# A change to a kernel

A Trainium2 kernel in raw Bass. Each change is traced through the code before it is run; then its result is given, and at the end why.

## The inputs

From the reference program:

~~~python
kernel_name = 'mk_conv_attn_hybrid_d2_conv_nchw128_r2_6cfd5d'
~~~

The reference program's inputs, by name, type and shape:

~~~text
x: float32 [2, 64, 32, 32]
L0_conv_Wq: float32 [64, 64]
L0_conv_bq: float32 [64]
L0_conv_Wk: float32 [64, 64]
L0_conv_bk: float32 [64]
L0_conv_Wv: float32 [64, 64]
L0_conv_bv: float32 [64]
L0_conv_Wo: float32 [64, 64]
L0_conv_bo: float32 [64]
L0_conv_gn_w: float32 [64]
L0_conv_gn_b: float32 [64]
L1_attn_v_matrix: float32 [4, 8, 1, 64, 64]
L1_attn_q_matrix: float32 [4, 8, 1, 64, 64]
L1_ffn_router_w: float32 [64, 8]
L1_ffn_router_b: float32 [8]
L1_ffn_expert_w: float32 [8, 64, 64]
L1_ffn_expert_b: float32 [8, 64]
~~~

## The kernel

This version passes the check below. Parts that the changes do not touch are left out, as marked.

~~~python
from contextlib import ExitStack
from concourse import mybir
ALU = mybir.AluOpType
ACT = mybir.ActivationFunctionType
AX_X = mybir.AxisListType.X
AX_XY = mybir.AxisListType.XY
AX_XYZ = mybir.AxisListType.XYZ
F32 = mybir.dt.float32
F32R = mybir.dt.float32r
BF16 = mybir.dt.bfloat16
U32 = mybir.dt.uint32
P = 128
B = 2
C = 64
N = 1024
H = 8
DH = C // H
NH = 512
HALVES = N // NH
TT = N // P
# ... lines 21 to 29 left out
E = 8
# ... lines 31 to 38 left out
HEAD_AT = 64
# ... lines 40 to 66 left out
ATTN_T_BANKS = (6, 0, 4)
ST_BANKS = (4, 5, 6)
WIDE_BANKS = (0, 4, 2)
WIDE_SMALL = 6
# ... lines 71 to 91 stand in the diff
            return ctx.enter_context(nc.sbuf_tensor(name, shape, dt))
        def sem(name):
            return ctx.enter_context(nc.semaphore(name))
        parts_dram = nc.dram_tensor("parts_scratch", (B, SPLIT, P, N), F32, kind="Internal").ap()
        psum = ctx.enter_context(nc.psum_tensor("psum", [P, 8, 512], F32))
        cen2 = psum[:, 2:6, :].rearrange("p a (h n) -> p (a h) n", h=2)
        x_sb = sb("x_sb", [P, N])
# ... lines 99 to 105 left out
        wo_sb = sb("wo_sb", [P, P])
        cols_sb = sb("cols_sb", [P, 4])
        bv_sb = sb("bv_sb", [P, P])
        vt_sb = sb("vt_sb", [P, LAYERS, 2, NHEAD // 2 * C])
# ... lines 110 to 116 stand in the diff
        ident, centre, neg_avg, avg, off_avg, ident_n = (consts_sb[:, i, :] for i in range(6))
        weight_sb = sb("weight_sb", [P, E])
        cbf_sb = sb("cbf_sb", [P, 1 + E // 2, P], BF16)
        ident_bf = cbf_sb[:, 0, :]
        select = cbf_sb[:, 1:, :]
        early = sb("early", [P, 8 * N])
        part = [early[:, 2 * s * N:2 * (s + 1) * N].rearrange("p (b n) -> p b n", b=B) for s in range(SPLIT)]
        rest = early[:, 4 * N:6 * N].rearrange("p (b n) -> p b n", b=B)
        rep_part = early[:, 6 * N:8 * N].rearrange("p (i n) -> p i n", n=NH)
        rep_q1 = sb("rep_q1", [P, NH])
        warm = sb("warm", [P, 2])
        qop = sb("qop", [P, B * PP, N], F32R)
        kop = sb("kop", [P, B * PP, N], F32R)
        v_aug = sb("v_aug", [P, TT, B, H, VW])
        half_max = sb("half_max", [P, 2, HALVES, 2 * HT])
# ... lines 132 to 135 left out
        max_row = sb("max_row", [SPLIT * 2 * HT, 2, P])
        probs = sb("probs", [P, P_RING, 2, NH])
        o_sb = sb("o_sb", [P, 2, QB])
        o_tok = sb("o_tok", [P, TOKEN_RING, HT * 2, DH + 1])
# ... lines 140 to 146 stand in the diff
        spare = probs[:].rearrange("p u j n -> p (u j n)").rearrange("p (a n) -> p a n", n=N)
        t1, z_t, t2 = (spare[:, i, :] for i in range(1, 4))
        gate_copy = spare[:, 4, :].rearrange("p (i n) -> p i n", n=NH)
        z, sq = (spare[:, i, :].rearrange("p (t c) -> p t c", c=P) for i in (6, 7))
        attn_t = sb("attn_t", [P, N])
        fill = attn_t[0:SPLIT, :].rearrange("p (v n) -> p v n", v=2)
        bn = sb("bn", [P, N // QB, 6])
# ... lines 154 to 156 left out
        rstd = sb("rstd", [P, TT * B])
# ... lines 158 to 167 left out
        cen_rw = sb("cen_rw", [P, P + B * E])
        lg = sb("lg", [P, TT * B, E])
        lg2 = sb("lg2", [P, TT * B, E])
        m1 = sb("m1", [P, TT * B])
        m2 = sb("m2", [P, TT * B])
        cand = sb("cand", [P, TT * B, E])
        pick = sb("pick", [P, TT * B])
        hot1 = sb("hot1", [P, TT * B, E])
        hot2 = sb("hot2", [P, TT * B, E])
        dlt = sb("dlt", [P, TT * B])
        ed = sb("ed", [P, TT * B])
        gate1 = sb("gate1", [P, TT * B])
        gates = sb("gates", [P, TT * B, E])
# ... lines 181 to 188 stand in the diff
            "slot_full slot_free st_full st_done rden_ready normed late_rows_full late_row_in late_t_full late_normed last_full last_normed attn_t_full attn_t_copied pv_done o_copied out_written pool_chain max_split "
# ... lines 190 to 197 stand in the diff
        parts_out = [sem(f"parts_out{b}") for b in range(B)]
        def max_jobs(g):
            start = LEAD + TOGETHER * (g + sum(e < g for e in CATCH_UP))
            return [v for v in range(start, start + TOGETHER * (1 + (g in CATCH_UP))) if v < UNITS]
        def rep_rows(tile, w, i):
            return tile[:, w, HEAD_AT * i:HEAD_AT * i + TOP_ROW].rearrange("p (r d) -> p r d", d=DH)
        def head_weights(w, i):
            return (wqk_sb[:, 0:1, :].rearrange("p o (d v) -> p o d v", d=DH)[:, :, :, w * H + i]
                    .broadcast_to([P, COMBOS, DH]))
        def head_units(w, i):
            return (ident.rearrange("p (o d v) -> p o d v", o=1, d=DH)[:, :, :, w * H + i]
                    .broadcast_to([P, COMBOS, DH]))
# ... lines 210 to 272 left out
        def _(sp):
# ... lines 274 to 289 left out
            def store_parts(b):
                sp.wait_ge(S[f"parts{b}"], HALVES)
                for s in range(SPLIT):
                    sp.dma_start(parts_dram[b, s, :, :], part[s][:, b, :]).then_inc(parts_out[b], 16)
            def operands(slot):
                b, pp = divmod(slot, PP)
                sp.wait_ge(parts_out[b], 16 * SPLIT)
                rows = parts_dram[b].rearrange("s (d v) n -> (s d) v n", d=DH)
                for i in range(2):
                    q, k = 2 * pp + i, H + 2 * pp + i
                    for op, v, at, first, size in ((qop, q, 0, 0, 2 * DH), (kop, k, 0, 0, 2 * DH),
                                                   (qop, q, 2 * DH, 0, 2 * DH), (kop, k, 2 * DH, DH, DH),
                                                   (kop, k, 3 * DH, 0, DH)):
                        to = HEAD_AT * i + at
                        sp.dma_start(op[to:to + size, slot, :].bitcast(F32),
                                     rows[first:first + size, v, :]).then_inc(ops_in[slot], 16)
            def max_rows(i):
                b, pp, qh = BLOCKS[i]
                sp.wait_ge(S["st_done"], st_index["max_t", i, 0] + 1)
# ... lines 309 to 321 left out
            sp.dma_start(consts_sb[:, 1:, :], consts[:, P:6 * P].rearrange("p (a n) -> p a n", n=P)).then_inc(S["in_rest"], 16)
            sp.dma_start(cbf_sb[:, 0, :], cbf[:, 0:P]).then_inc(S["in_c"], 16)
# ... lines 324 to 331 left out
            for at, source in ((weight_sb[:], consts[:, 6 * P:6 * P + E]), (cen_rw[:, 0:P], consts[:, P:2 * P]),
                               (rw_sb[:], router), (wo_sb[:], wo), (expw_sb[:], expw),
                               (rb_sb[:], rb_row),
                               (eye2_sb[:], consts[:, 6 * P + E:])):
                sp.dma_start(at, source).then_inc(S["in_rest"], 16)
            max_rows(8)
# ... lines 338 to 348 stand in the diff
            for i in range(10, LAST):
                max_rows(i)
            for n, (first, end) in enumerate(OUT_PIECES):
                sp.wait_ge(S["out_done"], n + 1)
                sp.dma_start(out[:, first:end], res[:, first:end]).then_inc(S["out_written"], 16)
            sp.wait_ge(S["out_written"], 16 * len(OUT_PIECES))
        @block.tensor
        def _(pe):
            pe.wait_ge(S["idle_ready"], 1)
            for _ in range(FIRST_IDLE):
                nc.tensor.matmul(psum[:, ST_BANKS[0], 0:P], idle[:, 0:P], idle[:],
                                 start=True, stop=True, skip_group_check=True)
# ... lines 361 to 380 left out
            def half_queries_and_keys(hf, c):
                return nc.tensor.matmul(psum[:, 4 + hf, c * QB:(c + 1) * QB], wqk_sb[:, 0, :],
                                        x_sb[:, hf * NH + c * QB:hf * NH + (c + 1) * QB], start=True, stop=True,
                                        skip_group_check=True)
# ... lines 385 to 517 left out
            def keep_warm(n, bank):
                for _ in range(n):
                    nc.tensor.matmul(psum[:, bank, 0:WARM_COLS], ident_bf, cbf_sb[:, 1:1 + WARM_COLS // P, :],
                                     start=True, stop=True, skip_group_check=True)
            def project(i):
# ... lines 523 to 531 left out
                nc.tensor.matmul(psum[:, PROJ_BANKS[i], 0:(end - first) * P], wo_sb[:],
                                 attn_t[:, first * P:end * P], start=True, stop=True,
                                 skip_group_check=True).then_inc(S["proj_full"], 1)
# ... lines 535 to 652 left out
            def image(b):
                return slice(b * C, (b + 1) * C)
# ... lines 655 to 699 left out
            for c in range(2):
                for b in range(B):
                    last = nc.tensor.matmul(psum[image(b), c, :], tt_f[image(b), :], z_t[image(b), c * NH:(c + 1) * NH],
                                            start=True, stop=True, skip_group_check=True)
                last.then_inc(S["attn2_full"], 1)
            pe.wait_ge(S["crw_ready"], 1)
            for i in range(4):
                pe.wait_ge(S["t2_ready"], i // 2 + 1 if i < 3 else 3)
                for t in range(QUARTER * i, QUARTER * (i + 1)):
# ... lines 709 to 741 stand in the diff
                elif r >= 0:
                    pe.wait_ge(S["gb_copied"], BY_POOL.index(r) + 1)
            def gates_over_rows(i):
                c, b, k = MOE[i]
# ... lines 746 to 756 stand in the diff
                        if r in BY_DVE:
                            pe.wait_ge(S["scaled_dve"], BY_DVE.index(r) + 1)
                        else:
# ... lines 760 to 767 stand in the diff
                    for i in range(pair, pair + B):
# ... lines 769 to 783 stand in the diff
            pool.wait_ge(S["pool_chain"], 1)
            nc.gpsimd.memset(v_aug[:, 0:TT // 2, :, :, :], 0.0).then_inc(S["pool_chain"], 1)
            pool.wait_ge(S["in_eye"], 16)
            for i in range(2):
                nc.gpsimd.tensor_copy(rep_rows(eye_rep, 0, i), head_units(0, i)).then_inc(S["eye_rep_ready"], 1)
            nc.gpsimd.tensor_copy(ident_r[:], ident).then_inc(S["ident_r_ready"], 1)
# ... lines 790 to 795 left out
            def pad(b):
                slots = slice(1, PP) if b == 0 else slice(PP, B * PP)
                for n, op in enumerate((qop, kop)):
# ... lines 799 to 801 left out
            for hf in range(HALVES):
                at = slice(hf * NH, (hf + 1) * NH)
                pool.wait_ge(S["parts0_in"], 2 * (hf + 1))
                nc.gpsimd.tensor_tensor(part[1][:, 0, at].bitcast(F32R), rest[:, 0, at], part[0][:, 0, at],
                                        ALU.subtract).then_inc(S["parts0"], 1)
            pool.wait_ge(S["rep_act"], len(CHUNKS) + 1)
            nc.gpsimd.tensor_tensor(qop[:, 0, NH:], rep_q1[:], rep_part[:, BY_POOL_CHUNK, :], ALU.add).then_inc(S["rep_pool"], 1)
            chain = [3]
            def link(ins):
                chain[0] += 1
                ins.then_inc(S["pool_chain"], 1)
                pool.wait_ge(S["pool_chain"], chain[0])
            split_done = {}
            def split(first, parts, rest_, last_inc):
                link(nc.gpsimd.tensor_copy(parts[0], first))
                link(nc.gpsimd.tensor_tensor(rest_, first, parts[0], ALU.subtract))
                link(nc.gpsimd.tensor_copy(parts[1], rest_))
                nc.gpsimd.tensor_tensor(parts[2], rest_, parts[1], ALU.subtract).then_inc(S[last_inc], 1)
                split_done[last_inc] = split_done.get(last_inc, 0) + 1
                pool.wait_ge(S[last_inc], split_done[last_inc])
            def normalize(blk):
# ... lines 823 to 825 left out
                nc.gpsimd.tensor_tensor(dst.rearrange("p t (h d) -> p t h d", h=2),
                                        o_tok[:, blk % TOKEN_RING, :, 0:DH].rearrange("p (t h) d -> p t h d", h=2),
                                        rden[:, blk % TOKEN_RING, :, :].rearrange("p t (h o) -> p t h o", o=1)
                                        .broadcast_to([P, HT, 2, DH]), ALU.mult).then_inc(S["normed"], 1)
            for blk in range(len(BLOCKS)):
# ... lines 831 to 835 left out
                if blk < DIRECT or blk == LAST:
# ... lines 837 to 841 left out
                    link(nc.gpsimd.tensor_copy(top, value))
                    nc.gpsimd.tensor_tensor(wide[:, :, :, TOP_ROW + 1:TOP_ROW + 2], value, top.bitcast(F32),
                                            ALU.subtract).then_inc(S["max_split"], 1)
                else:
# ... lines 846 to 849 left out
                    link(nc.gpsimd.tensor_copy(top.bitcast(F32R), value))
                    nc.gpsimd.tensor_tensor(low.bitcast(F32R), value, top, ALU.subtract).then_inc(S["max_split"], 1)
                pool.wait_ge(S["max_split"], blk + 1)
                if blk == 0:
# ... lines 854 to 856 left out
                    nc.gpsimd.tensor_tensor(v_at, v_at,
                                            bv_sb[:].rearrange("p (o h d) -> p o h d", o=1, d=DH).broadcast_to([P, TT, B * H, DH]),
                                            ALU.add).then_inc(S["v_ready"], 1)
# ... lines 860 to 866 stand in the diff
                    at = slice(hf * NH, (hf + 1) * NH)
                    pool.wait_ge(S["st_done"], st_index["qk", hf, 0] + 1)
                    link(nc.gpsimd.tensor_copy(part[0][:, 1, at].bitcast(F32R), rest[:, 1, at]))
                    nc.gpsimd.tensor_tensor(part[1][:, 1, at].bitcast(F32R), rest[:, 1, at], part[0][:, 1, at],
                                            ALU.subtract).then_inc(S["parts1"], 1)
                    pool.wait_ge(S["parts1"], hf + 1)
                    if hf == HALVES - 1:
                        pad(1)
                if blk == 11:
# ... lines 876 to 883 stand in the diff
                if i >= SCALED:
                    pool.wait_ge(S["moe_done"], i - SCALED + 1)
                if n == 0:
                    pool.wait_ge(S["yt_ready"], 4)
                nc.gpsimd.tensor_tensor(scaled[:, i % SCALED, :], gate_copy[:, n % 2, :],
                                        yt2[:, b, c * NH:(c + 1) * NH], ALU.mult).then_inc(S["scaled_pool"], 1)
                pool.wait_ge(S["scaled_pool"], n + 1)
        @block.scalar
        def _(act):
            act.dma_start(wqk_sb[:, 0, :], wqk[:, 0, :]).then_inc(S["in_w"], 16)
            act.wait_ge(S["warm"], 1)
            nc.scalar.activation(warm[:, 1:2], warm[:, 0:1], ACT.Exp).then_inc(S["warm"], 1)
            act.wait_ge(S["w_rep_zero"], 1)
            act.wait_ge(S["in_w"], 16)
            for i in range(2):
                nc.scalar.activation(rep_rows(w_rep, 1, i), head_weights(1, i), ACT.Copy).then_inc(S["k_rep_ready"], 1)
            def first_part(i, first, end):
                what, hf = CHUNKS[i]
                w = int(what == "k")
                nc.scalar.activation(rep_part[:, i, first:end].bitcast(F32R), psum[:, 4 + i, first:end], ACT.Identity,
                                     bias=rep_cols[:, 4 + w:5 + w], scale=rep_cols[:, 2 + w:3 + w]).then_inc(S["rep_act"], 1)
# ... lines 905 to 924 left out
            for hf in range(2):
                act.wait_ge(S["v_full"], hf + 1)
                nc.scalar.activation(v_aug[:, 4 * hf:4 * hf + 4, :, :, 0:DH].rearrange("p t b h d -> p t (b h) d"),
                                     psum[:, 6 + hf, :].rearrange("p (t h d) -> p t h d", t=4, d=DH),
                                     ACT.Copy).then_inc(S["v_out"], 1)
            def copy_output(blk):
# ... lines 931 to 935 left out
                nc.scalar.activation(o_sb[:, blk % 2, :], psum[:, PV_BANK, 0:QB], ACT.Copy).then_inc(S["o_copied"], 1)
# ... lines 937 to 975 left out
            nc.scalar.activation(attn_t[:, first * P:end * P], psum[:, ATTN_T_BANKS[2], 0:(end - first) * P],
                                 ACT.Copy).then_inc(S["attn_t_by_act"], 1)
            act.wait_ge(S["crw_full"], 1)
            nc.scalar.activation(cen_rw[:, P:], psum[:, 6, 0:B * E], ACT.Copy).then_inc(S["crw_ready"], 1)
            def roots(i, n):
                act.wait_ge(S["var_ready"], i)
                nc.scalar.activation(root[:, 0:n], ssq[:, 0:n], ACT.Abs_reciprocal_sqrt, bias=eps_col[:], scale=1.0 / C).then_inc(S["root_ready"], 1)
# ... lines 983 to 985 left out
            nc.scalar.activation(root[:, 0:1], psum[:, 5, 0:1], ACT.Abs_reciprocal_sqrt, bias=eps_col[:]).then_inc(S["root_ready"], 1)
# ... lines 987 to 992 left out
            for l in range(LAYERS):
                act.wait_ge(S["gv_full"], 2 * l + 1)
                for k in range(0, NHEAD // 2, 2):
                    nc.scalar.activation(gv[:, 0, k:k + 2, :],
                                         psum[:, 7, k * C:(k + 2) * C].rearrange("p (j c) -> p j c", c=C),
                                         ACT.Copy).then_inc(S["gv_act"], 1)
                act.wait_ge(S["tt_full"], l + 1)
                nc.scalar.activation(tt_l[:] if l < LAYERS - 1 else tt_f[:], psum[:, 7, 0:C],
                                     ACT.Copy).then_inc(S["tt_ready"], 1)
                if l < 2:
                    act.wait_ge(S["zt_full"], l + 1)
                    nc.scalar.activation(z_t[:, l * NH:(l + 1) * NH], psum[:, PROJ_BANKS[l], :], ACT.Copy).then_inc(S["zt_ready"], 1)
            for i in range(4):
                act.wait_ge(S["cen2_full"], i + 1)
                at = slice(QUARTER * i, QUARTER * (i + 1))
# ... lines 1008 to 1036 stand in the diff
            chain = [0]
            def link(ins):
                chain[0] += 1
                ins.then_inc(S["dve_chain"], 1)
                dve.wait_ge(S["dve_chain"], chain[0])
# ... lines 1042 to 1063 left out
            V.tensor_reduce(tops[:, 1:2], by_head[:, :, TOP_ROW:SCORE_ROWS], AX_XY, ALU.add).then_inc(S["marks_ready"], 1)
            dve.wait_ge(S["marks_ready"], 3)
            dve.wait_ge(S["small_full"], 1)
            V.tensor_tensor(rep_cols[:, 4:5], psum[:, SMALL_BANK, 0:1], rep_cols[:, 2:3], ALU.mult).then_inc(S["rep_cols_ready"], 1)
            V.scalar_tensor_tensor(out=rep_cols[:, 5:6], in0=psum[:, SMALL_BANK, 1:2], scalar=tops[:, 1:2],
                                   in1=rep_cols[:, 3:4], op0=ALU.add, op1=ALU.mult).then_inc(S["rep_cols_ready"], 1)
            V.tensor_tensor(rep_cols[:, 0:2], psum[:, SMALL_BANK, 0:2], tops[:], ALU.add).then_inc(S["rep_cols_ready"], 1)
            dve.wait_ge(S["rep_full"], 1)
            dve.wait_ge(S["rep_cols_ready"], 1)
            V.tensor_scalar(rep_part[:, 0, 0:QB].bitcast(F32R), psum[:, 4, 0:QB], rep_cols[:, 2:3], rep_cols[:, 4:5],
                            ALU.mult, ALU.add).then_inc(S["rep_part_ready"], 1)
            dve.wait_ge(S["rep_cols_ready"], 3)
            dve.wait_ge(S["rep_part_ready"], 1)
            def second_part(i, first, end):
                what, hf = CHUNKS[i]
                w = int(what == "k")
                V.scalar_tensor_tensor(out=(kop if w else qop)[:, 0, hf * NH + first:hf * NH + end],
                                       in0=psum[:, 4 + i, first:end], scalar=rep_cols[:, w:w + 1],
                                       in1=rep_part[:, i, first:end], op0=ALU.add, op1=ALU.add).then_inc(S["rep_dve"], 1)
# ... lines 1083 to 1172 left out
            def reciprocal_roots(norm):
                link(V.tensor_scalar(var_eps[:], ssq[:], -0.5 / C, -0.5 * EPS, ALU.mult, ALU.add))
                dve.wait_ge(S["root_ready"], norm + 1)
# ... lines 1176 to 1179 left out
            dve.wait_ge(S["root_ready"], 1)
            V.scalar_tensor_tensor(out=w, in0=y0, scalar=-0.5, in1=y0, op0=ALU.mult, op1=ALU.mult).then_inc(S["dve_chain"], 1)
            V.tensor_tensor(h, y0, cols_sb[:, 2:3], ALU.mult).then_inc(S["dve_chain"], 1)
            chain[0] += 2
            dve.wait_ge(S["dve_chain"], chain[0] - 1)
# ... lines 1185 to 1187 left out
            for i in LN1_ORDER:
# ... lines 1189 to 1191 left out
                V.scalar_tensor_tensor(out=t1[:, at], in0=psum[:, PROJ_BANKS[piece], at.start - PIECES[piece][0] * P:at.stop - PIECES[piece][0] * P],
                                       scalar=gain[:], in1=x_sb[:, at], op0=ALU.mult, op1=ALU.add).then_inc(S["t1_ready"], 1)
            def token_rstd(norm):
# ... lines 1195 to 1199 left out
                last.then_inc(S["var_ready"], 1)
                dve.wait_ge(S["var_ready"], norm)
                return reciprocal_roots(norm)
            link(token_rstd(1))
            for i in range(4):
                V.tensor_tensor(z[:, QUARTER * i:QUARTER * (i + 1), :].rearrange("p t (b c) -> p t b c", b=B),
                                psum[:, CEN_BANKS[i], 0:QUARTER * P].rearrange("p (t b c) -> p t b c", b=B, c=C),
                                rstd[:, 4 * i:4 * i + 4].rearrange("p (t b o) -> p t b o", b=B, o=1)
                                .broadcast_to([P, QUARTER, B, C]), ALU.mult).then_inc(S["z_ready"], 1)
            dve.wait_ge(S["gram0_full"], 1)
            V.tensor_copy(gram[:], psum[:, 6, 0:C]).then_inc(S["gram_ready"], 1)
            for l in range(LAYERS):
# ... lines 1212 to 1216 left out
                V.tensor_scalar(w_l[:], psum[:, 4, 0:C], 1.0 / (N * NHEAD), None, ALU.mult).then_inc(S["w_ready"], 1)
# ... lines 1218 to 1222 left out
            for first, size in ((0, NH), (NH, QB), (NH + QB, QB)):
                dve.wait_ge(S["attn2_full"], first // NH + 1)
                V.tensor_tensor(t2[:, first:first + size], psum[:, first // NH, first % NH:first % NH + size],
                                t1[:, first:first + size], ALU.add).then_inc(S["t2_ready"], 1)
# ... lines 1227 to 1290 stand in the diff
                if i >= SCALED:
                    dve.wait_ge(S["moe_done"], i - SCALED + 1)
# ... lines 1293 to 1299 stand in the diff
                                ALU.add).then_inc(S["out_done"], 1)
def kernel(**inputs):
    import numpy as np
# ... lines 1303 to 1311 left out
    x = get["x"].reshape(P, N)
# ... lines 1313 to 1326 left out
    expb = np.zeros((P, P), f32)
    expb[:3 * B * E] = np.tile(diag(get["ffn_expert_b"]), (3, 1))
# ... lines 1329 to 1332 left out
    centre = eye - diag(np.full((C, C), 1.0 / C, f32))
    consts = np.concatenate([eye, centre, -avg, avg, diag(np.ones((C, C), f32)), eye * (N * NHEAD),
                             np.broadcast_to(np.arange(E, 0, -1, dtype=f32), (P, E)), np.tile(np.eye(C, dtype=f32), (B, 1))], 1)
# ... lines 1336 to 1363 left out
~~~

## The check

Each version is built for the chip and then run in the instruction-level simulator with its race detector on. The run must end, and the outputs must be finite and agree with the reference within bounds. A version can fail by a data race, a semaphore race, a deadlock, NaN or inf, wrong values, a read of memory that it has not written, or a refusal by the build. The simulator fills memory that was never written with NaN and refuses most reads of bytes that still belong to an earlier tile.

## Change 1, to the kernel above

~~~diff
--- before.py
+++ after.py
@@ -71,21 +71,22 @@
 PV_BANK = 7
 P_RING = 8
 IN_REST = 10
-IN_GATES = 12
+IN_GATES = 8
 PROJ_BANKS = (1, 3, 2)
 CEN_BANKS = (0, 2, 4, 5)
 QUARTER = N // P // 4
 LN1_ORDER = (2, 3, 0, 1)
 PIECES = ((0, 4), (4, 6), (6, 8))
 YT_BANKS = (6, 7, 0, 1)
-GT_BANKS = (2, 5)
+GT_BANK = 2
 GB_BANKS = (3, 4, 0, 1, 5, 2)
 MOE_BANKS = (6, 7)
 OUT_PIECES = ((0, NH), (NH, NH + QB), (NH + QB, N))
 MOE = [(c, b, k) for c in range(2) for k in range(E // 2) for b in range(B)]
-BY_POOL = [i for i in range(B, len(MOE) - B) if i % 3 == 2]
+BY_POOL = [5, 7]
 BY_DVE = [i for i in range(len(MOE)) if i not in BY_POOL]
 SCALED = 6
+GATE_ROWS = 32
 def conv_attn_hybrid_kernel(nc, x, wqk, sel, wv, wo, cols, bv_row, vt, q_pairs, router, expw, expb, rb_row, consts, cbf, ones, out):
     with ExitStack() as ctx:
         def sb(name, shape, dt=F32):
@@ -110,7 +111,8 @@
         q_pair = sb("q_pair", [P, LAYERS, NHEAD // 2, C])
         rw_sb = sb("rw_sb", [P, B * E])
         expw_sb = sb("expw_sb", [P, E // 2, C])
-        expb_sb = sb("expb_sb", [P, P])
+        expb_sb = sb("expb_sb", [HALVES * GATE_ROWS, P])
+        cen_dup = sb("cen_dup", [P, 2, C])
         rb_sb = sb("rb_sb", [P, E])
         consts_sb = sb("consts_sb", [P, 6, P])
         eye2_sb = sb("eye2_sb", [P, C])
@@ -140,7 +142,7 @@
         rden = sb("rden", [P, TOKEN_RING, HT, 2])
         attn = sb("attn", [P, TT, B, C])
         spare_q = early
-        y = spare_q[:, 0:2 * N].rearrange("p (t b u c) -> p t b u c", t=TT, b=B, u=2)
+        bias_t = spare_q[0:HALVES * GATE_ROWS, 0:NH]
         yt2 = spare_q[:, 2 * N:4 * N].rearrange("p (b n) -> p b n", b=B)
         res = spare_q[:, 4 * N:5 * N]
         scaled = spare_q[:, 5 * N:5 * N + SCALED * NH].rearrange("p (i n) -> p i n", n=NH)
@@ -181,8 +183,9 @@
         gate_rest = sb("gate_rest", [P, TT * B, E])
         gate_part = sb("gate_part", [P, TT, P], BF16)
         gate_t = sb("gate_t", [P, N], BF16)
-        expb_part = sb("expb_part", [P, 3, P], BF16)
-        expb_rest = sb("expb_rest", [P, P])
+        share = sb("share", [P, TT * B])
+        gates_s = sb("gates_s", [P, TT * B, E])
+        bias_gates = sb("bias_gates", [P, TT // 2, HALVES * GATE_ROWS])
         names = (
             "warm w_rep_zero in_x0 in_x1 in_w in_cols in_eye in_wqk1 in_v in_c in_bv idle_ready eye_rep_ready k_units_ready tops_zero marks_ready w_rep_ready k_rep_ready rep_part_ready fill_ready padded in_fill "
             "eps_ready attn_t_by_act share_ready halves_zero in_gates maxima_done small_full rep_cols_ready rep_full rep_act rep_dve rep_pool first_row_in ident_r_ready v_out parts0 parts0_in parts1 in_rest zeroed_v v_ready qk_full v_full "
@@ -190,8 +193,8 @@
             "dve_chain proj_full crw_full crw_ready mean_ready off_full mean_full neg_mean_ready off_sq_ready var_full centred off_avg_ready "
             "x_shifted t1_ready cen1_full sq1_ready z_ready gram0_full zt_full zt_ready gv_full gv_act gv_dve "
             "m_full w_ready u_full u_ready tt_full tt_ready gram_full gram_ready attn2_full t2_ready cen2_full sq2_ready "
-            "y_ready yt_full yt_ready logits_read delta_ready exp2_ready gate_zeroed gate_split gt_full "
-            "gt0_ready var_ready root_ready rstd_ready gt1_ready gb_full gb_copied scaled_dve scaled_pool moe_done out_done expb_split").split()
+            "yt_full yt_ready logits_read delta_ready exp2_ready gate_zeroed gate_split gate_split1 gt_full "
+            "gt0_ready var_ready root_ready rstd_ready gt1_ready gb_full gb_copied scaled_dve scaled_pool moe_done out_done late_hot bias_done mixed gates_ready bias_t_full bias_t_ready cen_dup_ready").split()
         S = {n: sem(n) for n in names}
         ops_in = [sem(f"ops_in{slot}") for slot in range(B * PP)]
         mrow_in = [sem(f"mrow_in{i}") for i in range(2)]
@@ -338,11 +341,11 @@
             sp.dma_start(vt_sb[:], vt).then_inc(S["in_rest"], 16)
             max_rows(9)
             sp.dma_start(q_pair[:], q_pairs).then_inc(S["in_rest"], 16)
-            sp.wait_ge(S["halves_zero"], 2)
+            sp.wait_ge(S["halves_zero"], 1)
             for b in range(B):
+                sp.dma_start(expb_sb[b * GATE_ROWS:b * GATE_ROWS + B * E, :], expb[0:B * E, :]).then_inc(S["in_gates"], 16)
                 for part_ in range(3):
                     to, at = b * HALF_ROWS + part_ * E, (part_ * B + b) * E
-                    sp.dma_start(expb_sb[to:to + E, :], expb[at:at + E, :]).then_inc(S["in_gates"], 16)
                     sp.dma_start(select[to:to + E, :, :],
                                  cbf[at:at + E, (1 + b * (E // 2)) * P:(1 + (b + 1) * (E // 2)) * P]
                                  .rearrange("p (k n) -> p k n", n=P)).then_inc(S["in_gates"], 16)
@@ -709,33 +712,34 @@
                     last = nc.tensor.matmul(cen2[:, t, 0:P + B * E], t2[:, t * P:(t + 1) * P], cen_rw[:],
                                             start=True, stop=True, skip_group_check=True)
                 last.then_inc(S["cen2_full"], 1)
-            keep_warm(44, YT_BANKS[3])
+            pe.wait_ge(S["cen_dup_ready"], 2)
             for c in range(2):
-                if c:
-                    keep_warm(10, YT_BANKS[3])
-                pe.wait_ge(S["y_ready"], TT * B // 2 * (c + 1))
                 for b in range(B):
-                    for t in range(4 * c, 4 * c + 4):
-                        last = nc.tensor.transpose(psum[:, YT_BANKS[2 * c + b], (t % 4) * P:(t % 4 + 1) * P],
-                                                   y[:, t, b, :, :], ident)
-                    last.then_inc(S["yt_full"], 1)
-            keep_warm(3, GB_BANKS[0])
-            pe.wait_ge(S["logits_read"], 1)
-            for c in range(2):
-                pe.wait_ge(S["gate_split"], c + 1)
+                    nc.tensor.matmul(psum[:, YT_BANKS[2 * c + b], :], cen_dup[image(b), :, :].rearrange("p u c -> p (u c)"),
+                                     t2[image(b), c * NH:(c + 1) * NH], start=True, stop=True).then_inc(S["yt_full"], 1)
+            pe.wait_ge(S["logits_read"], 2)
+            keep_warm(34, GB_BANKS[0])
+            def gates_to_rows(c):
                 for t in range(TT // 2):
-                    last = nc.tensor.transpose(psum[:, GT_BANKS[c], t * P // 2:(t + 1) * P // 2].bitcast(BF16),
+                    last = nc.tensor.transpose(psum[:, GT_BANK, t * P // 2:(t + 1) * P // 2].bitcast(BF16),
                                                gate_part[:, c * TT // 2 + t, :], ident_bf)
                 last.then_inc(S["gt_full"], 1)
+            def bias_gates_to_rows():
+                pe.wait_ge(S["gates_ready"], 2)
+                pe.wait_ge(S["gt1_ready"], 1)
+                for t in range(TT // 2):
+                    last = nc.tensor.transpose(psum[0:HALVES * GATE_ROWS, GT_BANK, t * P:(t + 1) * P], bias_gates[:, t, :], ident)
+                last.then_inc(S["bias_t_full"], 1)
+            pe.wait_ge(S["gate_split"], 1)
+            gates_to_rows(0)
             pe.wait_ge(S["gt0_ready"], 1)
-            pe.wait_ge(S["expb_split"], 1)
             def gate_bank_free(i):
                 if i < len(GB_BANKS) and GB_BANKS[i] in YT_BANKS:
                     pe.wait_ge(S["yt_ready"], YT_BANKS.index(GB_BANKS[i]) + 1)
-                if i < len(GB_BANKS) and GB_BANKS[i] == GT_BANKS[1]:
-                    pe.wait_ge(S["gt1_ready"], 1)
                 if i == len(MOE) // 2:
                     pe.wait_ge(S["gt1_ready"], 1)
+                if i >= len(GB_BANKS) and GB_BANKS[i % len(GB_BANKS)] == GT_BANK:
+                    pe.wait_ge(S["bias_t_ready"], 1)
                 r = i - len(GB_BANKS)
                 if r in BY_DVE:
                     pe.wait_ge(S["scaled_dve"], BY_DVE.index(r) + 1)
@@ -746,11 +750,12 @@
                 rows = slice(b * HALF_ROWS, (b + 1) * HALF_ROWS)
                 nc.tensor.matmul(psum[:, GB_BANKS[i % len(GB_BANKS)], :], select[rows, k, :],
                                  gate_t[rows, c * NH:(c + 1) * NH], start=True, stop=True).then_inc(S["gb_full"], 1)
-            def expert_bias(c):
-                for s in range(3):
-                    nc.tensor.matmul(psum[:, MOE_BANKS[c], :], expb_part[:, s, :],
-                                     gate_t[:, c * NH:(c + 1) * NH], start=s == 0, stop=False,
-                                     skip_group_check=True)
+            def expert_biases():
+                pe.wait_ge(S["bias_t_ready"], 1)
+                for c in range(HALVES):
+                    at = slice(c * GATE_ROWS, c * GATE_ROWS + B * E)
+                    nc.tensor.matmul(psum[:, MOE_BANKS[c], :], expb_sb[at, :], bias_t[at, :], start=False, stop=False,
+                                     skip_group_check=True).then_inc(S["bias_done"], 1)
             def experts(first, end):
                 for pair in range(first, end, B):
                     for r in range(pair, pair + B):
@@ -760,8 +765,10 @@
                             pe.wait_ge(S["scaled_pool"], BY_POOL.index(r) + 1)
                     for r in range(pair, pair + B):
                         c, b, k = MOE[r]
+                        if k == 0 and b == 0:
+                            pe.wait_ge(S["yt_ready"], c + 1)
                         nc.tensor.matmul(psum[b * C:(b + 1) * C, MOE_BANKS[c], :], expw_sb[:, k, :],
-                                         scaled[:, r % SCALED, :], start=False, stop=k == E // 2 - 1,
+                                         scaled[:, r % SCALED, :], start=k == 0, stop=False,
                                          skip_group_check=True).then_inc(S["moe_done"], 1)
             def broadcasts(first, end):
                 for pair in range(first, end, B):
@@ -769,15 +776,18 @@
                         gate_bank_free(i)
                     for i in range(pair, pair + B):
                         gates_over_rows(i)
-            broadcasts(0, 4)
-            expert_bias(0)
-            broadcasts(4, 6)
-            expert_bias(1)
-            experts(0, 2)
-            broadcasts(6, 12)
-            experts(2, 8)
-            broadcasts(12, 16)
-            experts(8, 16)
+            broadcasts(0, 8)
+            pe.wait_ge(S["gate_split1"], 1)
+            pe.wait_ge(S["gb_copied"], BY_POOL.index(len(GB_BANKS) - 1) + 1)
+            gates_to_rows(1)
+            experts(0, 4)
+            bias_gates_to_rows()
+            broadcasts(8, 10)
+            experts(4, 8)
+            broadcasts(10, 16)
+            experts(8, 10)
+            expert_biases()
+            experts(10, 16)
         @block.gpsimd
         def _(pool):
             nc.gpsimd.memset(eye_rep[:], 0.0).then_inc(S["pool_chain"], 1)
@@ -860,7 +870,6 @@
                     pool.wait_ge(S["v_ready"], 1)
                 if blk == DIRECT:
                     nc.gpsimd.memset(select.bitcast(U32), 0).then_inc(S["halves_zero"], 1)
-                    nc.gpsimd.memset(expb_sb[:], 0.0).then_inc(S["halves_zero"], 1)
                     nc.gpsimd.memset(gate_part[:].bitcast(U32), 0).then_inc(S["gate_zeroed"], 1)
                     pool.wait_ge(S["gate_zeroed"], 1)
                 for hf in range(HALVES if blk == 1 else 0):
@@ -876,8 +885,38 @@
                     pool.wait_ge(S["in_eye"], 16)
                     pool.wait_ge(S["in_rest"], 16 * IN_REST)
                     nc.gpsimd.tensor_tensor(off_avg, ident, neg_avg, ALU.add).then_inc(S["off_avg_ready"], 1)
-                    pool.wait_ge(S["in_gates"], 16 * IN_GATES)
-                    split(expb_sb[:], [expb_part[:, s, :] for s in range(3)], expb_rest[:], "expb_split")
+                    nc.gpsimd.memset(bias_gates[:], 0.0).then_inc(S["gate_zeroed"], 1)
+                    pool.wait_ge(S["gate_zeroed"], 2)
+                    for b in range(B):
+                        at = slice(b * C, (b + 1) * C)
+                        nc.gpsimd.tensor_copy(cen_dup[at, :, :], centre[at, at].rearrange("p (o c) -> p o c", o=1)
+                                              .broadcast_to([C, 2, C])).then_inc(S["cen_dup_ready"], 1)
+                        pool.wait_ge(S["cen_dup_ready"], b + 1)
+            def late(v):
+                return v[:, TT * B // 2:]
+            def each(v):
+                return late(v).rearrange("p (a o) -> p a o", o=1).broadcast_to([P, TT * B // 2, E])
+            G = nc.gpsimd
+            pool.wait_ge(S["late_hot"], 1)
+            link(G.tensor_tensor(late(hot2), late(hot2), each(ed), ALU.mult))
+            link(G.tensor_tensor(late(gates), late(hot1), late(hot2), ALU.add))
+            pool.wait_ge(S["share_ready"], 3)
+            link(G.tensor_tensor(late(gates_s), late(gates), each(share), ALU.mult))
+            def tiles(v):
+                return late(v).rearrange("p (t b) e -> p t b e", b=B)
+            def gp(s):
+                return gate_part[:, TT // 2:, :].rearrange("p t (b r) -> p t b r", b=B)[:, :, :, s * E:(s + 1) * E]
+            link(G.tensor_copy(gp(0), tiles(gates_s)))
+            link(G.tensor_tensor(tiles(gate_rest), tiles(gates_s), gp(0), ALU.subtract))
+            link(G.tensor_copy(gp(1), tiles(gate_rest)))
+            G.tensor_tensor(gp(2), tiles(gate_rest), gp(1), ALU.subtract).then_inc(S["gate_split1"], 1)
+            pool.wait_ge(S["mixed"], 1)
+            for c in range(HALVES):
+                at = slice(c * TT * B // 2, (c + 1) * TT * B // 2)
+                G.tensor_tensor(bias_gates[:, :, c * GATE_ROWS:c * GATE_ROWS + B * E].rearrange("p t (b e) -> p t b e", b=B),
+                                gates[:, at, :].rearrange("p (t b) e -> p t b e", b=B),
+                                gate1[:, at].rearrange("p (t b o) -> p t b o", b=B, o=1).broadcast_to([P, TT // 2, B, E]),
+                                ALU.mult).then_inc(S["gates_ready"], 1)
             for n, i in enumerate(BY_POOL):
                 c, b, k = MOE[i]
                 pool.wait_ge(S["gb_copied"], n + 1)
@@ -1008,29 +1047,29 @@
                 nc.scalar.activation(sq[:, at, :], cen2[:, at, 0:P], ACT.Square).then_inc(S["sq2_ready"], 1)
             roots(2, TT * B)
             nc.scalar.activation(warm[:, 1:2], warm[:, 0:1], ACT.Exp).then_inc(S["warm"], 1)
-            act.wait_ge(S["logits_read"], 1)
-            for t in range(TT):
-                if t == TT - 3:
-                    act.wait_ge(S["delta_ready"], 1)
-                    nc.scalar.activation(ed[:], dlt[:], ACT.Exp).then_inc(S["exp2_ready"], 1)
-                for b in range(B):
-                    nc.scalar.activation(y[:, t, b, :, :],
-                                         cen2[:, t:t + 1, b * C:(b + 1) * C].broadcast_to([P, 2, C]), ACT.Copy,
-                                         scale=rstd[:, t * B + b:t * B + b + 1]).then_inc(S["y_ready"], 1)
-            for i in range(4):
+            def channels(i):
                 c, b = divmod(i, 2)
                 act.wait_ge(S["yt_full"], i + 1)
                 nc.scalar.activation(yt2[:, b, c * NH:(c + 1) * NH], psum[:, YT_BANKS[i], :],
                                      ACT.Copy).then_inc(S["yt_ready"], 1)
-            act.wait_ge(S["gt_full"], 2)
-            nc.scalar.activation(gate_t[:, NH:], psum[:, GT_BANKS[1], 0:NH // 2].bitcast(BF16),
-                                 ACT.Copy).then_inc(S["gt1_ready"], 1)
-            for n, i in enumerate(BY_POOL):
+            def gates_aside(n):
+                i = BY_POOL[n]
                 act.wait_ge(S["gb_full"], i + 1)
-                if n >= 2:
-                    act.wait_ge(S["scaled_pool"], n - 1)
                 nc.scalar.activation(gate_copy[:, n % 2, :], psum[:, GB_BANKS[i % len(GB_BANKS)], :],
                                      ACT.Copy).then_inc(S["gb_copied"], 1)
+            channels(0)
+            channels(1)
+            act.wait_ge(S["delta_ready"], 1)
+            nc.scalar.activation(ed[:], dlt[:], ACT.Exp).then_inc(S["exp2_ready"], 1)
+            channels(2)
+            channels(3)
+            gates_aside(0)
+            gates_aside(1)
+            act.wait_ge(S["gt_full"], 2)
+            nc.scalar.activation(gate_t[:, NH:], psum[:, GT_BANK, 0:NH // 2].bitcast(BF16),
+                                 ACT.Copy).then_inc(S["gt1_ready"], 1)
+            act.wait_ge(S["bias_t_full"], 1)
+            nc.scalar.activation(bias_t, psum[0:HALVES * GATE_ROWS, GT_BANK, :], ACT.Copy).then_inc(S["bias_t_ready"], 1)
         @block.vector
         def _(dve):
             V = nc.vector
@@ -1227,64 +1266,74 @@
             token_rstd(2).then_inc(S["rstd_ready"], 1)
             dve.wait_ge(S["rstd_ready"], 1)
             G8 = TT * B // 2
+            def of(v):
+                return v[:, 0:G8]
+            def over_e(v):
+                return of(v).rearrange("p (a o) -> p a o", o=1).broadcast_to([P, G8, E])
+            def over_tokens(v):
+                return v[:].rearrange("p (o e) -> p o e", o=1).broadcast_to([P, G8, E])
+            dve.wait_ge(S["in_rest"], 16 * IN_REST)
+            for c in range(2):
+                at = slice(c * TT // 2, (c + 1) * TT // 2)
+                V.tensor_tensor(lg[:, c * G8:(c + 1) * G8, :].rearrange("p (t b) e -> p t b e", b=B),
+                                cen2[:, at, P:P + B * E].rearrange("p t (b e) -> p t b e", b=B),
+                                rstd[:, c * G8:(c + 1) * G8].rearrange("p (t b o) -> p t b o", b=B, o=1)
+                                .broadcast_to([P, TT // 2, B, E]), ALU.mult).then_inc(S["logits_read"], 1)
             def halves(step):
                 for c in range(2):
                     dve.wait_ge(S["dve_chain"], chain[0] - 1)
                     chain[0] += 1
-                    step(c).then_inc(S["dve_chain"], 1)
-            def of(v, c):
-                return v[:, c * G8:(c + 1) * G8]
-            def over_e(v, c):
-                return of(v, c).rearrange("p (a o) -> p a o", o=1).broadcast_to([P, G8, E])
-            def over_tokens(v):
-                return v[:].rearrange("p (o e) -> p o e", o=1).broadcast_to([P, G8, E])
-            dve.wait_ge(S["in_rest"], 16 * IN_REST)
-            V.tensor_tensor(lg[:].rearrange("p (t b) e -> p t b e", b=B),
-                            cen2[:, :, P:P + B * E].rearrange("p t (b e) -> p t b e", b=B),
-                            rstd[:].rearrange("p (t b o) -> p t b o", b=B, o=1).broadcast_to([P, TT, B, E]),
-                            ALU.mult).then_inc(S["logits_read"], 1)
-            dve.wait_ge(S["logits_read"], 1)
-            halves(lambda c: V.tensor_tensor(of(lg, c), of(lg, c), over_tokens(rb_sb), ALU.add))
+                    step(slice(c * G8, (c + 1) * G8)).then_inc(S["dve_chain"], 1)
+            def to_e(v, at):
+                return v[:, at].rearrange("p (a o) -> p a o", o=1).broadcast_to([P, G8, E])
             def largest_of(logits, largest):
-                halves(lambda c: V.tensor_reduce(of(largest, c), of(logits, c), AX_X, ALU.max))
+                halves(lambda at: V.tensor_reduce(largest[:, at], logits[:, at, :], AX_X, ALU.max))
             def weigh_places(logits, largest):
-                halves(lambda c: V.tensor_tensor(of(cand, c), of(logits, c), over_e(largest, c), ALU.is_equal))
-                halves(lambda c: V.tensor_tensor(of(cand, c), of(cand, c), over_tokens(weight_sb), ALU.mult))
-                halves(lambda c: V.tensor_reduce(of(pick, c), of(cand, c), AX_X, ALU.max))
-            def one_hot(hot):
-                halves(lambda c: V.tensor_tensor(of(hot, c), over_tokens(weight_sb), over_e(pick, c), ALU.is_equal))
+                halves(lambda at: V.tensor_tensor(cand[:, at, :], logits[:, at, :], to_e(largest, at), ALU.is_equal))
+                halves(lambda at: V.tensor_tensor(cand[:, at, :], cand[:, at, :], over_tokens(weight_sb), ALU.mult))
+                halves(lambda at: V.tensor_reduce(pick[:, at], cand[:, at, :], AX_X, ALU.max))
+            dve.wait_ge(S["logits_read"], 2)
+            halves(lambda at: V.tensor_tensor(lg[:, at, :], lg[:, at, :], over_tokens(rb_sb), ALU.add))
             largest_of(lg, m1)
             weigh_places(lg, m1)
-            one_hot(hot1)
-            halves(lambda c: V.scalar_tensor_tensor(out=of(lg2, c), in0=of(hot1, c), scalar=-3e38, in1=of(lg, c),
-                                                    op0=ALU.mult, op1=ALU.add))
+            halves(lambda at: V.tensor_tensor(hot1[:, at, :], over_tokens(weight_sb), to_e(pick, at), ALU.is_equal))
+            halves(lambda at: V.scalar_tensor_tensor(out=lg2[:, at, :], in0=hot1[:, at, :], scalar=-3e38, in1=lg[:, at, :],
+                                                     op0=ALU.mult, op1=ALU.add))
             largest_of(lg2, m2)
             dve.wait_ge(S["dve_chain"], chain[0])
             V.tensor_tensor(dlt[:], m2[:], m1[:], ALU.subtract).then_inc(S["delta_ready"], 1)
             weigh_places(lg2, m2)
+            dve.wait_ge(S["dve_chain"], chain[0] - 1)
+            chain[0] += 1
+            V.tensor_tensor(of(hot2), over_tokens(weight_sb), over_e(pick), ALU.is_equal).then_inc(S["dve_chain"], 1)
+            dve.wait_ge(S["dve_chain"], chain[0] - 1)
+            V.tensor_tensor(hot2[:, G8:, :], over_tokens(weight_sb), to_e(pick, slice(G8, 2 * G8)), ALU.is_equal).then_inc(S["late_hot"], 1)
             dve.wait_ge(S["exp2_ready"], 1)
             V.tensor_scalar(gate1[:], ed[:], 1.0, None, ALU.add).then_inc(S["share_ready"], 1)
-            one_hot(hot2)
+            dve.wait_ge(S["dve_chain"], chain[0])
+            chain[0] += 1
+            V.tensor_tensor(of(hot2), of(hot2), over_e(ed), ALU.mult).then_inc(S["dve_chain"], 1)
             dve.wait_ge(S["share_ready"], 1)
             V.reciprocal(gate1[:], gate1[:]).then_inc(S["share_ready"], 1)
-            halves(lambda c: V.tensor_tensor(of(hot2, c), of(hot2, c), over_e(ed, c), ALU.mult))
-            halves(lambda c: V.tensor_tensor(of(gates, c), of(hot1, c), of(hot2, c), ALU.add))
+            dve.wait_ge(S["dve_chain"], chain[0])
+            V.tensor_tensor(of(gates), of(hot1), of(hot2), ALU.add).then_inc(S["mixed"], 1)
             dve.wait_ge(S["share_ready"], 2)
-            halves(lambda c: V.tensor_tensor(of(gates, c), of(gates, c), over_e(gate1, c), ALU.mult))
+            V.tensor_tensor(share[:], gate1[:], rstd[:], ALU.mult).then_inc(S["share_ready"], 1)
+            dve.wait_ge(S["mixed"], 1)
+            dve.wait_ge(S["share_ready"], 3)
+            link(V.tensor_tensor(of(gates_s), of(gates), over_e(share), ALU.mult))
             dve.wait_ge(S["gate_zeroed"], 1)
-            def by_tile(v, c):
-                return of(v, c).rearrange("p (t b) e -> p t b e", b=B)
-            def gp(s, c):
-                return gate_part[:, c * TT // 2:(c + 1) * TT // 2, :].rearrange("p t (b r) -> p t b r", b=B)[:, :, :, s * E:(s + 1) * E]
-            halves(lambda c: V.tensor_copy(gp(0, c), by_tile(gates, c)))
-            halves(lambda c: V.tensor_tensor(by_tile(gate_rest, c), by_tile(gates, c), gp(0, c), ALU.subtract))
-            halves(lambda c: V.tensor_copy(gp(1, c), by_tile(gate_rest, c)))
-            for c in range(2):
-                dve.wait_ge(S["dve_chain"], chain[0] - 1 + c)
-                V.tensor_tensor(gp(2, c), by_tile(gate_rest, c), gp(1, c), ALU.subtract).then_inc(S["gate_split"], 1)
+            def by_tile(v):
+                return of(v).rearrange("p (t b) e -> p t b e", b=B)
+            def gp(s):
+                return gate_part[:, 0:TT // 2, :].rearrange("p t (b r) -> p t b r", b=B)[:, :, :, s * E:(s + 1) * E]
+            link(V.tensor_copy(gp(0), by_tile(gates_s)))
+            link(V.tensor_tensor(by_tile(gate_rest), by_tile(gates_s), gp(0), ALU.subtract))
+            link(V.tensor_copy(gp(1), by_tile(gate_rest)))
+            V.tensor_tensor(gp(2), by_tile(gate_rest), gp(1), ALU.subtract).then_inc(S["gate_split"], 1)
             dve.wait_ge(S["gt_full"], 1)
-            V.tensor_copy(gate_t[:, 0:NH], psum[:, GT_BANKS[0], 0:NH // 2].bitcast(BF16)).then_inc(S["gt0_ready"], 1)
-            for n, i in enumerate(BY_DVE):
+            V.tensor_copy(gate_t[:, 0:NH], psum[:, GT_BANK, 0:NH // 2].bitcast(BF16)).then_inc(S["gt0_ready"], 1)
+            for i in BY_DVE:
                 c, b, k = MOE[i]
                 dve.wait_ge(S["gb_full"], i + 1)
                 dve.wait_ge(S["yt_ready"], 2 * c + b + 1)
@@ -1293,7 +1342,9 @@
                 V.tensor_tensor(scaled[:, i % SCALED, :], psum[:, GB_BANKS[i % len(GB_BANKS)], :],
                                 yt2[:, b, c * NH:(c + 1) * NH], ALU.mult).then_inc(S["scaled_dve"], 1)
             dve.wait_ge(S["moe_done"], len(MOE) // 2)
+            dve.wait_ge(S["bias_done"], 1)
             V.tensor_tensor(res[:, 0:NH], psum[:, MOE_BANKS[0], :], t2[:, 0:NH], ALU.add).then_inc(S["out_done"], 1)
+            dve.wait_ge(S["bias_done"], 2)
             dve.wait_ge(S["moe_done"], len(MOE))
             for first, end in OUT_PIECES[1:]:
                 V.tensor_tensor(res[:, first:end], psum[:, MOE_BANKS[1], first - NH:end - NH], t2[:, first:end],
~~~

### Trace

1. Hunks in order.
 - Constants: `IN_GATES` 8, single `GT_BANK = 2`, `BY_POOL = [5, 7]`, `GATE_ROWS = 32`.
 - Buffers: `expb_sb` shrinks to 64 rows. `cen_dup`, `share`, `gates_s`, `bias_gates` are new. `y` is replaced by `bias_t` over `early`.
 - Semaphores: `y_ready` and `expb_split` go. `late_hot`, `mixed`, `gates_ready`, `gate_split1`, `bias_t_full`, `bias_t_ready`, `bias_done`, `cen_dup_ready` come.
 - SP: `halves_zero` wait 1, and four `in_gates` DMAs per image.
 - PE: centred channels come from matmuls into banks 6, 7, 0, 1. Bank 2 takes three transposes in turn. The expert order is new.
 - Pool: `expb_sb` memset, `in_gates` wait and split are removed. `cen_dup`, the late half of the gates, and `bias_gates` are added.
 - ACT: `channels`, `ed`, `gates_aside`, `gate_t` second half, `bias_t`.
 - DVE: first-half gates, `share`, and the final waits.

2. Can the SP loads land wrongly? One memset of `select` still gives `halves_zero` 1. Rows 0..15 and 32..47 of `expb_sb` are loaded from `expb[0:16]`, the first copy of the tiled block diagonal. `expert_biases` reads exactly these: c=0 uses 0:16 and c=1 uses 32:48. Shapes are lhsT [16,128], rhs [16,512]. The unwritten rows are never named.

3. Who waits for these loads now? The only printed wait was `pool.wait_ge(S["in_gates"], 16 * IN_GATES)`, and it is removed, as is `pe.wait_ge(S["expb_split"], 1)`. PE reads `select` in `gates_over_rows` and in `keep_warm`, and `expb_sb` in `expert_biases`. Lines 361 to 380 and 535 to 652 are left out and could hold a PE wait using the constant 8. This stays open and cannot be decided from the print.

4. New channel matmuls: `cen_dup[image(b)]` is [64,128] and `t2[image(b), ...]` is [64,512]; the output is [128,512], one bank, with both operands starting at partition 64b. `cen_dup_ready` 2 is waited. Banks 0 and 1 were read by the t2 adds, and `t2_ready` 3 is waited before the last centring matmul. The scale is deferred: `share = gate1 * rstd` enters `gates_s`, so the product gate × y is unchanged arithmetically.

5. Bank 2 over time: cen2 is read by Square (before `var_ready`, hence before the logits) and by the logits, and `pe.wait_ge(S["logits_read"], 2)` closes both. `gates_to_rows(0)` is read by DVE and `gt0_ready` follows. Broadcast i=5 uses `GB_BANKS[5]` = 2; ACT copies it, and `gb_copied` index 0 + 1 = 1 is waited. `gates_to_rows(1)` is read by ACT, then `gt1_ready` 1 precedes the bias transposes. Those cover 4 × 128 columns of 64 rows. `bias_t_ready` 1 precedes i=11 (11 % 6 = 5, bank 2). Every reuse has its wait.

6. Do the broadcasts and experts deadlock? i=6 and 7 need `scaled_dve` 1 and 2, which DVE supplies with no `moe_done` wait. DVE's i=6 needs `moe_done` 1, given by `experts(0, 4)`, whose inputs 0..3 are all DVE's. Pool's i=7 needs `gb_copied` 2 and `moe_done` 2. i=8 and 9 need `scaled_dve` 3 and 4. `experts(4, 8)` needs `scaled_dve` 6 and `scaled_pool` 2, reachable. i=14 needs r=8: DVE index 6, count 7, requiring `gb_full` 9 and `moe_done` 3, both earlier on PE. i=15 is alike. `experts(8,10)` precedes the biases, and the tail proceeds. No cycle appears.

7. Accumulation in banks 6 and 7: k=0 starts on partitions 0..63 for b=0 and 64..127 for b=1. These are separate quadrants, so by the Trainium skill's PSUM page the second start leaves the first alone. `yt_ready` c+1 frees bank 6 at 1 and bank 7 at 2. Biases come after k=0 in each bank. `stop` is never set; the skill states `last_mm` has no observable effect. DVE waits `bias_done` 1 and `moe_done` 8 before bank 6, then 2 and 16 before bank 7.

8. `bias_gates`: Pool zeroes it and waits `gate_zeroed` 2, then writes columns c·32..c·32+15. Its reads of the first half of `gates` are covered by `mixed` 1, and its own late half by `link`. `gate1` has its reciprocal at `share_ready` 2, and Pool waited 3. PE waits `gates_ready` 2.

9. Late half on Pool, inputs one by one. `pool.wait_ge(S["late_hot"], 1)` is followed at once by `link(G.tensor_tensor(late(hot2), late(hot2), each(ed), ALU.mult))`.
 - `hot2[:, G8:]`: written by the instruction that increments `late_hot`. Covered.
 - `hot1` late: written several chained DVE steps before. Covered.
 - `ed`: written by ACT with `nc.scalar.activation(ed[:], dlt[:], ACT.Exp).then_inc(S["exp2_ready"], 1)`. Does `late_hot` imply `exp2_ready`?

10. The DVE order is `delta_ready`, `weigh_places`, first-half `hot2`, second-half `hot2` with `late_hot`, and only then `dve.wait_ge(S["exp2_ready"], 1)`. The `late_hot` instruction waits only `dve_chain`, all of it DVE's own work. Thus its increment carries nothing from ACT's Exp. ACT meanwhile does `channels(0)`, `channels(1)`, waits `delta_ready`, then computes `ed`. Pool has no wait on `exp2_ready`; its next wait that would imply it, `share_ready` 3, stands two instructions after the read. The Pool lines here are contiguous in the diff, so no unseen wait sits between `late_hot` and the multiply. Earlier Pool waits cannot cover it, since Exp depends on `dlt`, produced at the end of this same pass. The write of `ed` and the read by Pool are unordered.

11. Does timing hide it? The six halves of `weigh_places` plus two `hot2` instructions lie between `delta_ready` and `late_hot`, so Exp may often finish first and the values be right. The race detector asks for an order, not luck. The DVE twin of the operation is fine: its `of(hot2) * over_e(ed)` stands after the `exp2_ready` wait.

12. Remaining: `share[:]` waits `share_ready` 2, `gates_s` late waits 3, and `gate_split1` is waited by PE before `gates_to_rows(1)`. `gate_copy` has two slots for two uses. These close.

13. Weighing: the unordered `ed` (ACT write, Pool read) exists on every schedule as a missing edge. The `in_gates` question in step 3 would be the same kind of fault. If Pool really ran first, unwritten `ed` would be read, but the intervening DVE work makes that less likely. The forecast is a data race on `ed`.

Verdict before the run: it fails with a data race (chance of passing: 4 in 100).

### Result

The version failed with a data race.

~~~text
RaceCondition: Single-core race (core 0)
READ(ed) without proper synchronization with prior op WRITE(ed) which is Activation instruction #336, but this READ is only synchronized with Activation instructions through #332.
Prior Instruction I-3803 : ACT Activation wait:S[delta_ready]>=1 out=[dt.float32@ed_set:[[16, 128], [1, 16]]] in=[dt.float32@dlt_set:[[16, 128], [1, 16]], 0, 1, 0] func=ActivationFunctionType.Exp  update:S[exp2_ready]++1
[cut]
~~~

## Trying a fix

Steps 9 and 10 found this fault: the message's `WRITE(ed)` is ACT's Exp after `delta_ready`, raising `exp2_ready`, and the unsynchronized read is Pool's `each(ed)` multiply. Pool must wait for `exp2_ready` itself; delaying `late_hot` on DVE would be less direct.

~~~diff
--- before.py
+++ after.py
@@ -899,4 +899,5 @@
             G = nc.gpsimd
             pool.wait_ge(S["late_hot"], 1)
+            pool.wait_ge(S["exp2_ready"], 1)
             link(G.tensor_tensor(late(hot2), late(hot2), each(ed), ALU.mult))
             link(G.tensor_tensor(late(gates), late(hot1), late(hot2), ALU.add))
~~~

The wait orders the late `hot2` multiply after the only increment of `exp2_ready`, so the read of `ed` follows its write. ACT's Exp needs `yt_full` 2 and `delta_ready`, neither of which depends on this Pool block, so no cycle arises. DVE's own use of `ed` already waits. What remains is the `in_gates` wait, likely in left-out PE lines, and races behind the first report. Chance of passing: 86 in 100.

The patched version passed the check.

The run confirms that one wait on Pool cures the fault in the simulator; the patched version was not run on a chip. It gives up only the overlap of Pool's late multiply with ACT's Exp. "Pool must wait for `exp2_ready` itself" is too strong: DVE's own wait moved ahead of the `late_hot` instruction would also order the read. The forecast's `in_gates` wait is a guess at left-out lines.

## Why change 1 failed

The deciding rule, from the Trainium skill's architecture overview, is that engines run in parallel and are ordered only through semaphores, so a signal from DVE vouches for ACT's work only if DVE waited for it first. Before the change, the printed readers of `ed` stood on DVE behind `dve.wait_ge(S["exp2_ready"], 1)`; moving the late half to Pool left that protection behind. A chip has the same hazard: if Pool arrives first it multiplies by whatever `ed` held before.

The trace in hindsight. The forecast was right, and by the true cause; steps 9 and 10 decided it and hold.

Step 3 rested on left-out lines: no wait for `in_gates` is printed in the changed version. The patched version adds only the one Pool wait and passes, which settles in the simulator that those loads are ordered, though not by which line. It likewise supports the closures of steps 4 to 8 there, not on a chip. Step 11's view that timing may hide the fault was not tested.

To carry over. When part of a computation moves to another engine, check for every operand that its instructions read that the read is ordered after that operand's writer, by the new engine's own wait or by a signal raised after a wait for that writer; the old engine's wait, standing after the signal that starts the new one, does not carry over.
